# A change to a kernel

A Trainium2 kernel in raw Bass for eight cores. Each change is traced through the code before it is run; then its result is given, and at the end why.

## The inputs

The reference program's inputs, by name, type and shape, before any split over the cores:

~~~text
dense_ctx: float32 [512, 16]
ids: int32 [512, 39]
tbl_0: float32 [125000, 16]
tbl_1: float32 [1000, 16]
tbl_2: float32 [125000, 16]
tbl_3: float32 [125000, 16]
tbl_4: float32 [125000, 16]
tbl_5: float32 [125000, 16]
tbl_6: float32 [1250, 16]
tbl_7: float32 [1250, 16]
tbl_8: float32 [12500, 16]
tbl_9: float32 [1250, 16]
tbl_10: float32 [1000, 16]
tbl_11: float32 [12500, 16]
tbl_12: float32 [125000, 16]
tbl_13: float32 [125000, 16]
tbl_14: float32 [1000, 16]
tbl_15: float32 [1250, 16]
tbl_16: float32 [12500, 16]
tbl_17: float32 [1000, 16]
tbl_18: float32 [125000, 16]
tbl_19: float32 [12500, 16]
tbl_20: float32 [125000, 16]
tbl_21: float32 [125000, 16]
tbl_22: float32 [125000, 16]
tbl_23: float32 [125000, 16]
tbl_24: float32 [1000, 16]
tbl_25: float32 [125000, 16]
tbl_26: float32 [1000, 16]
tbl_27: float32 [12500, 16]
tbl_28: float32 [125000, 16]
tbl_29: float32 [12500, 16]
tbl_30: float32 [1250, 16]
tbl_31: float32 [1250, 16]
tbl_32: float32 [1000, 16]
tbl_33: float32 [1250, 16]
tbl_34: float32 [1250, 16]
tbl_35: float32 [12500, 16]
tbl_36: float32 [1250, 16]
tbl_37: float32 [12500, 16]
tbl_38: float32 [1250, 16]
W_top1: float32 [400, 512]
b_top1: float32 [512]
W_top2: float32 [512, 256]
b_top2: float32 [256]
W_top3: float32 [256, 1]
L0_rec_W0: float32 [128, 1521]
L0_rec_b0: float32 [128]
L0_rec_W1: float32 [128, 4992]
L0_rec_b1: float32 [128]
L0_rec_W2: float32 [128, 4992]
L0_rec_b2: float32 [128]
~~~

## The kernel

This version passes the check below. Parts that the changes do not touch are left out, as marked.

~~~python
from contextlib import ExitStack
import numpy as np
import concourse.bass as bass
from concourse import mybir
ALU = mybir.AluOpType
ACT = mybir.ActivationFunctionType
AX_X = mybir.AxisListType.X
F32 = mybir.dt.float32
F32R = mybir.dt.float32r
I32 = mybir.dt.int32
CORES = 8
P = 128
BANK = 512
BATCH, F, D = 512, 39, 16
H = 128
B = BATCH // CORES
TILE_B = P // D
TILES = B // TILE_B
SINGLES = 2
GATHERS = 3
GATHER_F = F // GATHERS
ROWS = TILE_B * GATHER_F
GROUP = P // F
GROUP_ROWS = GROUP * F
GROUPS = (TILES - SINGLES) // GROUP
GROUP_AT = SINGLES * GATHERS
NGATHER = GROUP_AT + GROUPS * TILE_B
UNITS = SINGLES + GROUPS
def unit_of(t):
    return t if t < SINGLES else SINGLES + (t - SINGLES) // GROUP
def tiles_of(u):
    first = u if u < SINGLES else SINGLES + (u - SINGLES) * GROUP
    return first, first + (1 if u < SINGLES else GROUP)
def gathers_of(u):
    first = u * GATHERS if u < SINGLES else GROUP_AT + (u - SINGLES) * TILE_B
    return first, first + (GATHERS if u < SINGLES else TILE_B)
NDELTA = (F + 1) // 2
PAIRS = NDELTA * F
CHUNK_DELTAS = P // F
PAIR_ROWS = CHUNK_DELTAS * F
PAIR_CHUNKS = -(-NDELTA // CHUNK_DELTAS)
PAD_PAIRS = PAIR_CHUNKS * PAIR_ROWS
QUAD_PARTS = [[(0, 2), (2, 4), (4, PAIR_CHUNKS)], [(0, 4), (4, PAIR_CHUNKS)]]
WRAPPED = F + NDELTA - 1
WRAPPED_ROWS = F + PAIR_CHUNKS * CHUNK_DELTAS - 1
JC = BANK // H
CHUNKS = -(-F // JC)
FIELDS = [list(range(c * JC, min(F, c * JC + JC))) for c in range(CHUNKS)]
VBANKS = 5
LAST_G2_BANK = (TILES * CHUNKS - VBANKS) % VBANKS
ACT_CHUNKS = [[1, 3, 5, 7, 9]] + [[1, 4, 6, 8]] * (TILES - 2) + [[0, 2, 4, 6]]
DVE_CHUNKS = [[c for c in range(CHUNKS) if c not in a] for a in ACT_CHUNKS]
NPROD = max(len(a) for a in ACT_CHUNKS)
G2_FIRST = 12
G2_FIELDS = [(0, G2_FIRST), (G2_FIRST, F + 1)]
FE = F + 1
K_TOP = 3
N1, N2 = 512, 256
M1, M2 = N1 // P, N2 // P
WIDE = 96
QUARTER = 32
QUARTERS = P // QUARTER
HALF_B = QUARTER
HALF_T = HALF_B // TILE_B
# ... lines 65 to 67 left out
NCOLS = COL_WT3 + M2
CONST_IDENT, CONST_TILE = 0, P
CONST_BSEL = CONST_TILE + TILE_B
CONST_JSEL = CONST_BSEL + TILE_B
CONST_FOLD = CONST_JSEL + GATHER_F
NCONST = CONST_FOLD + HALF_B
X0_AT = PAIR_CHUNKS * P
SIDE_X1, SIDE_G2 = 0, P
TURN_AT = 3
TURN_OUT_AT = 4
PAIR_PRODUCTS_AT = 2
FORM_AT = {(1, 1): 2, (3, 1): 3}
FIRST_AT = {(1, 3): 2, (1, 9): 3, (2, 4): 4, (3, 4): 5, (4, 4): 6, (5, 4): 7}
PRODUCTS_AT = {(1, 4): 2, (2, 0): 3, (2, 6): 4, (3, 6): 5, (4, 6): 6, (5, 6): 7}
G2_AT = {(2, 1): 0, (3, 1): 1, (4, 1): 2, (4, 9): 3, (5, 9): 4, (6, 9): 5, (7, 7): 6}
Z1_AT = 5
LAYER0_FROM = [5, 6] + [2] * (TILES - 2)
LAYER0_PARTS = [range(0, 3), range(3, 5), range(5, 7)]
SPREAD_IN = {2: 2, 4: 3}
Z3_TILE, Z3_AT = 6, 4
W1_AHEAD = [2] * 4 + [4] * (CHUNKS - 4)
LO_FIRST = 4
B1_AT = 4
WARM = [16, 4, 1, 0]
GATHER_STEPS = [0, 3, 6, TILE_B]
def parts_done(t, n):
    return sum(len(QUAD_PARTS[u]) for u in range(t)) + n
def x0_done(u):
    return 2 * min(u, SINGLES) + max(u - SINGLES, 0) + 1
def dve_chunk(t, c):
    return c in DVE_CHUNKS[t]
def sums_done(t, c):
    before = sum(len(FIELDS[x]) for u in range(t) for x in DVE_CHUNKS[u])
    return before + sum(len(FIELDS[x]) for x in DVE_CHUNKS[t] if x <= c)
def muls_done(t, k):
    before = sum(len(FIELDS[x]) for u in range(t) for x in ACT_CHUNKS[u])
    return before + sum(len(FIELDS[x]) for x in ACT_CHUNKS[t][:k + 1])
def partials_done(t, i):
    return sum(len(ACT_CHUNKS[u]) + 1 for u in range(t)) + i
def build_program():
    return bass.Bass("TRN2", target_bir_lowering=False)
def bass_dlrm(nc, table, index, consts, cols, w0, b1, w1, w2, dense, wt1_h, wt1_d, wt2_h, y):
    ctx = ExitStack()
    with ctx:
        def sb(name, shape, dt=F32):
            return ctx.enter_context(nc.sbuf_tensor(name, shape, dt))
        def sem(name):
            return ctx.enter_context(nc.semaphore(name))
# ... lines 116 to 128 left out
        spread = sb("spread", [P, TILES, TILE_B, FE])
# ... lines 130 to 132 left out
        x0_rows = nc.dram_tensor("x0_rows", (TILES - SINGLES, WRAPPED_ROWS, P), F32, kind="Internal").ap()
# ... lines 134 to 142 left out
        acc = sb("acc", [P, 2, 2 * H])
        prod = sb("prod", [P, 2, NPROD, JC * H])
        partial = sb("partial", [P, 2, JC * H])
        x2 = sb("x2", [P, 2, H])
        g2_flat = sb("g2_flat", [P, F * B + WIDE])
        g2_sb = g2_flat[:, 0:FE * B].rearrange("p (j b) -> p j b", b=B)
# ... lines 149 to 152 left out
        z1 = sb("z1", [P, WIDE])
        z3_parts = sb("z3_parts", [P, 2, H])
        z3 = sb("z3", [P, WIDE])
        dense_sb = sb("dense_sb", [D, WIDE])
        wt1 = sb("wt1", [P, K_TOP, N1])
        wt1_dense = sb("wt1_dense", [D, N1])
        wt2 = sb("wt2", [P, M1, N2])
        h1 = sb("h1", [P, M1, WIDE])
        h2 = sb("h2", [P, M2, WIDE])
        y_row = sb("y_row", [1, B])
        v = ctx.enter_context(nc.psum_tensor("v", [P, VBANKS, BANK], F32))
        quad_ps = ctx.enter_context(nc.psum_tensor("quad_ps", [P, 2 * BANK], F32))
        side = ctx.enter_context(nc.psum_tensor("side", [P, BANK], F32))
        x0_ps = [v[:, VBANKS - 1, 0:F] if u == 1 else quad_ps[:, X0_AT:X0_AT + GROUP_ROWS] for u in range(UNITS)]
        def quad_part_ps(t, a, b):
            if t == 0 and a < QUAD_PARTS[0][0][1]:
                return v[0:PAIR_ROWS, 1, a * P:b * P]
            return quad_ps[0:PAIR_ROWS, a * P:b * P]
        idle_ps = v[:, 0, 0:P]
        pair_first = quad_ps[0:PAIR_ROWS, BANK:BANK + P]
        x1_ps = [side[:, SIDE_X1:SIDE_X1 + P] if t < SINGLES else quad_ps[:, 0:P] for t in range(TILES)]
        g2_ps = [side[:, SIDE_G2:SIDE_G2 + TILE_B * FE]] * (TILES - 1) + [v[:, LAST_G2_BANK, 0:TILE_B * FE]]
        h1_ps = [quad_ps[:, (c // 2) * BANK + (c % 2) * WIDE:][:, 0:WIDE] for c in range(M1)]
        z3_parts_ps = [quad_ps[:, BANK:BANK + H], v[:, (LAST_G2_BANK + 1) % VBANKS, 0:H]]
        z3_ps = [quad_ps[:, BANK + H:BANK + H + HALF_B], side[:, 0:HALF_B]]
        h2_ps = [v[:, (LAST_G2_BANK + 2 + c) % VBANKS, 0:WIDE] for c in range(M2)]
        y_ps = v[0:1, (LAST_G2_BANK + 2 + M2) % VBANKS, 0:WIDE]
        s_index, s_const, s_cols, s_b1, s_w0 = (sem(n) for n in ("s_index", "s_const", "s_cols", "s_b1", "s_w0"))
        s_w1 = [sem(f"s_w1_{c}") for c in range(CHUNKS)]
        s_w2 = sem("s_w2")
        s_top, s_out = sem("s_top"), sem("s_out")
        s_field = [[sem(f"s_field{u}_{n}") for n in range(GATHERS)] for u in range(SINGLES)]
        s_gathered = [sem(f"s_gathered{u}") for u in range(SINGLES, UNITS)]
        s_x0_rows = [sem(f"s_x0_rows{t}") for t in range(SINGLES, TILES)]
        s_pairs = [sem(f"s_pairs{t}") for t in range(SINGLES, TILES)]
# ... lines 188 to 195 left out
        s_x0 = sem("s_x0")
        s_spread = sem("s_spread")
        s_spread_group = sem("s_spread_group")
        s_quad_t = sem("s_quad_t")
        s_quad_ps = sem("s_quad_ps")
        s_quad = sem("s_quad")
# ... lines 202 to 208 left out
        s_sum = sem("s_sum")
        s_mul = sem("s_mul")
        s_partial = sem("s_partial")
        s_x2 = sem("s_x2")
        s_g2_ps = sem("s_g2_ps")
        s_g2 = sem("s_g2")
        s_g2_last = sem("s_g2_last")
# ... lines 216 to 218 left out
        s_h1_ps, s_h2_ps, s_y_ps = sem("s_h1_ps"), sem("s_h2_ps"), sem("s_y_ps")
        s_h1_act, s_h1_dve, s_h2_act, s_h2_dve = (sem(n) for n in ("s_h1_act", "s_h1_dve", "s_h2_act", "s_h2_dve"))
        s_y = sem("s_y")
        def chunk_cols(c):
            return slice(FIELDS[c][0] * H, (FIELDS[c][-1] + 1) * H)
        block = ctx.enter_context(nc.Block())
        @block.sync
        def _(sp):
# ... lines 227 to 230 left out
            for c in range(CHUNKS):
# ... lines 232 to 235 left out
                sp.dma_start(w_raw[:, chunk_cols(c)], w1[:, chunk_cols(c)]).then_inc(s_w1[c], 16)
            def lay_w2(c):
                a, b = FIELDS[c][0] * H, (FIELDS[c + 1][-1] + 1) * H
                sp.dma_start(w2_sb[:, a:b], w2[:, a:b]).then_inc(s_w2, 16)
            def lay_rows(t):
                u = unit_of(t)
                row = (t - tiles_of(u)[0]) * F
                g, h = gathers_of(u)
                sp.wait_ge(s_gathered[u - SINGLES], 16 * TILE_B)
                for at, n in ((0, F), (F, WRAPPED_ROWS - F)):
                    sp.dma_start(x0_rows[t - SINGLES, at:at + n, :].rearrange("j (g d) -> j g d", d=D),
                                 emb[row:row + n, g:h, :]).then_inc(s_x0_rows[t - SINGLES], 16)
            def lay_pairs(t):
                rows = x0_rows[t - SINGLES, :, :]
                sp.wait_ge(s_x0_rows[t - SINGLES], 32)
                if t - 2 >= SINGLES:
                    sp.wait_ge(s_quad_rows, t - 1 - SINGLES)
                else:
                    sp.wait_ge(s_w0_sum, 1)
                for e in range(CHUNK_DELTAS):
                    second = bass.AP(tensor=rows.tensor, offset=rows.offset + e * P,
                                     ap=[[P, F], [CHUNK_DELTAS * P, PAIR_CHUNKS], [1, P]])
                    sp.dma_start(pair_second[e * F:(e + 1) * F, t % 2, :].rearrange("j (c p) -> j c p", p=P),
                                 second).then_inc(s_pairs[t - SINGLES], 16)
            for t in range(SINGLES, TILES):
                first, end = tiles_of(unit_of(t))
                if t == first:
                    lay_rows(t)
                lay_pairs(t)
                if t == first:
                    for other in range(first + 1, end):
                        lay_rows(other)
                if 2 * (t - SINGLES) < CHUNKS:
                    lay_w2(2 * (t - SINGLES))
            sp.wait_ge(s_zeros, 1)
            sp.dma_start(dense_sb[:, 0:B], dense).then_inc(s_top, 16)
            sp.dma_start(wt1_dense[:, :], wt1_d).then_inc(s_top, 16)
            sp.dma_start(wt1[:, :, :], wt1_h).then_inc(s_top, 16)
            sp.dma_start(wt2[:, :, :], wt2_h).then_inc(s_top, 16)
            sp.wait_ge(s_y, 1)
# ... lines 276 to 278 left out
        def _(pool):
            def gather(u, first=0, end=None):
                a, b = gathers_of(u)
                rows = ROWS if u < SINGLES else GROUP_ROWS
                for g in range(a + first, b if end is None else a + end):
                    nc.gpsimd.indirect_dma_start(
                        emb[0:rows, g, :], None, table,
                        bass.IndirectOffsetOnAxis(row_of[0:rows, g:g + 1], 0)).then_inc(
                            s_field[u][g - a] if u < SINGLES else s_gathered[u - SINGLES], 16)
            def spread_x0(t):
                pool.wait_ge(s_x0, x0_done(t))
                pool.wait_ge(s_ready, 1)
                nc.gpsimd.tensor_tensor(
                    spread[:, t, :, 0:F], tile_mask.unsqueeze(2).broadcast_to([P, TILE_B, F]),
                    x0[:, t, 0:F].unsqueeze(1).broadcast_to([P, TILE_B, F]), ALU.mult).then_inc(s_spread, 1)
            def sum_products(t):
                into, last = partial[:, t % 2, :], len(ACT_CHUNKS[t]) - 1
                for k in range(1, last + 1):
# ... lines 297 to 299 left out
                    elif t >= 2:
                        pool.wait_ge(s_x2, t - 1)
                    pool.wait_ge(s_mul, muls_done(t, k))
                    nc.gpsimd.tensor_tensor(into[:, 0:w], prod[:, t % 2, 0, 0:w] if k == 1 else into[:, 0:w],
                                            prod[:, t % 2, k, 0:w], ALU.add).then_inc(s_partial, 1)
                pool.wait_ge(s_partial, partials_done(t, last))
                nc.gpsimd.tensor_tensor(into[:, 0:2 * H], into[:, 0:2 * H], into[:, 2 * H:4 * H],
                                        ALU.add).then_inc(s_partial, 1)
            def finish_x2(t):
                into = partial[:, t % 2, :]
                pool.wait_ge(s_partial, partials_done(t, len(ACT_CHUNKS[t])))
                if t < TILES - 1:
                    pool.wait_ge(s_sum, sums_done(t, CHUNKS))
                    nc.gpsimd.tensor_tensor(into[:, 0:2 * H], into[:, 0:2 * H], acc[:, t % 2, :],
                                            ALU.add).then_inc(s_partial, 1)
                    pool.wait_ge(s_partial, partials_done(t + 1, 0))
                if t >= 2:
                    pool.wait_ge(s_g2_ps, t - 1)
                nc.gpsimd.tensor_tensor(x2[:, t % 2, :], into[:, 0:H], into[:, H:2 * H], ALU.add).then_inc(s_x2, 1)
            for one in (z1, z2, z3, dense_sb):
                nc.gpsimd.memset(one[:, B:WIDE], 0.0)
            for several in (h1, h2):
                ins = nc.gpsimd.memset(several[:, :, B:WIDE], 0.0)
            ins.then_inc(s_zeros, 1)
            pool.wait_ge(s_index, 16)
            nc.gpsimd.tensor_tensor(row_of[:, :], index_raw[:, 0, :], index_raw[:, 1, :], ALU.add).then_inc(s_row_of, 1)
# ... lines 326 to 339 left out
        def _(act):
            def w1_high(c):
                act.wait_ge(s_w1[c], 16)
                nc.scalar.activation(w1_hi[:, chunk_cols(c)], w_raw[:, chunk_cols(c)], ACT.Copy).then_inc(s_w1_hi, 1)
            def copy_x0(u):
                a, b = tiles_of(u)
                formed = x0_ps[u][:, 0:(b - a) * F].rearrange("p (t j) -> p t j", j=F)
                act.wait_ge(s_x0_ps, u + 1)
                nc.scalar.activation(x0[:, a:b, 0:F], formed, ACT.Copy).then_inc(s_x0, 1)
                if u < SINGLES:
                    nc.scalar.activation(x0[:, a:b, F:WRAPPED], formed[:, :, 0:WRAPPED - F], ACT.Copy).then_inc(s_x0, 1)
            def spread_part(u, n):
                a, b = tiles_of(u)
                if n == 0:
                    act.wait_ge(s_ready, 1)
                    act.wait_ge(s_x0, x0_done(u))
                nc.scalar.activation(spread[:, a:b, n, 0:F], x0[:, a:b, 0:F], ACT.Copy,
                                     scale=tile_mask[:, n:n + 1]).then_inc(s_spread_group, 1)
            def copy_quad(t):
                for part, (a, b) in enumerate(QUAD_PARTS[t]):
                    act.wait_ge(s_quad_ps, parts_done(t, part + 1))
                    nc.scalar.activation(quad[:, t % 2, a * P:b * P], quad_part_ps(t, a, b), ACT.Copy).then_inc(s_quad, 1)
            def x1_high(t):
                if t == 0:
                    act.wait_ge(s_cols, 16)
                act.wait_ge(s_x1_ps, t + 1)
                nc.scalar.activation(x1_hi[:, t, :], x1_ps[t], ACT.Identity,
                                     bias=col_sb[:, COL_B0:COL_B0 + 1]).then_inc(s_x1_hi, 1)
            def products(t, c):
                k = ACT_CHUNKS[t].index(c)
                act.wait_ge(s_v, t * CHUNKS + c + 1)
                if t >= 2 and k == 0:
                    act.wait_ge(s_x2, t - 1)
                for x, j in enumerate(FIELDS[c]):
                    nc.scalar.activation(prod[:, t % 2, k, x * H:(x + 1) * H],
                                         v[:, (t * CHUNKS + c) % VBANKS, x * H:(x + 1) * H],
                                         ACT.Copy, scale=x0[:, t, j:j + 1]).then_inc(s_mul, 1)
            def g2_out(t):
                act.wait_ge(s_g2_ps, t + 1)
                nc.scalar.activation(g2_sb[:, :, t * TILE_B:(t + 1) * TILE_B],
                                     g2_ps[t].rearrange("p (b j) -> p j b", b=TILE_B), ACT.Copy).then_inc(s_g2, 1)
            def z3_out(half):
                act.wait_ge(s_z3_parts_ps, half + 1)
                nc.scalar.activation(z3_parts[:, half, :], z3_parts_ps[half], ACT.Copy).then_inc(s_z3_parts, 1)
            def z3_full(half):
                act.wait_ge(s_z3_ps, half + 1)
                nc.scalar.activation(z3[:, half * HALF_B:(half + 1) * HALF_B], z3_ps[half], ACT.Identity,
                                     bias=b2_x16[:, 0:1]).then_inc(s_z3, 1)
            act.wait_ge(s_const, 16)
            nc.scalar.activation(choose[:, :, :, :], ident[0:GROUP_ROWS, 0:GROUP_ROWS].rearrange(
                "r (t j) -> r t j", j=F).unsqueeze(2).broadcast_to([GROUP_ROWS, GROUP, CHUNK_DELTAS, F]),
                ACT.Copy).then_inc(s_choose, 1)
            for c in range(2):
                w1_high(c)
            copy_x0(0)
            w1_high(2)
            copy_quad(0)
            w1_high(3)
            x1_high(0)
            copy_x0(1)
            nc.scalar.mul(b0_x16[:, :], col_sb[:, COL_B0:COL_B0 + 1], float(D)).then_inc(s_scaled, 1)
            nc.scalar.mul(b2_x16[:, :], col_sb[:, COL_B2:COL_B2 + 1], float(D)).then_inc(s_scaled, 1)
            for t in range(TILES):
                for c in range(CHUNKS):
                    if t == 0 and c + LO_FIRST < CHUNKS:
                        w1_high(c + LO_FIRST)
                    if c == TURN_OUT_AT and t + 1 < SINGLES:
# ... lines 407 to 411 left out
                    if c == LAYER0_FROM[t] + len(LAYER0_PARTS) and t + 1 < TILES:
                        x1_high(t + 1)
                    if not dve_chunk(t, c):
                        products(t, c)
                    if (t, c) in G2_AT:
                        g2_out(G2_AT[t, c])
                    if (t, c) == (Z3_TILE + 1, 1):
                        z3_out(0)
                    if (t, c) == (Z3_TILE + 1, 7):
                        z3_full(0)
                    if (t, c) == (TILES - 1, Z1_AT):
                        act.wait_ge(s_z1, TILES)
                        act.wait_ge(s_scaled, 2)
                        nc.scalar.activation(z1[:, 0:B], z1_raw[:, :], ACT.Identity,
                                             bias=b0_x16[:, 0:1]).then_inc(s_z1_full, 1)
            z3_out(1)
# ... lines 428 to 432 left out
            act.wait_ge(s_h2_ps, 1)
            nc.scalar.activation(h2[:, 0, 0:B], h2_ps[0][:, 0:B], ACT.Relu, bias=col_sb[:, COL_BT2:COL_BT2 + 1]).then_inc(s_h2_act, 1)
            act.wait_ge(s_y_ps, 1)
            nc.scalar.activation(y_row[:, :], y_ps[:, 0:B], ACT.Copy).then_inc(s_y, 1)
        @block.vector
        def _(dve):
            def w1_low(c):
                dve.wait_ge(s_w1_hi, c + 1)
                nc.vector.tensor_tensor(w1_lo[:, chunk_cols(c)], w_raw[:, chunk_cols(c)], w1_hi[:, chunk_cols(c)].bitcast(F32),
                                        ALU.subtract).then_inc(s_w1_lo, 1)
            def spread_emb(t):
                if t == 0:
                    dve.wait_ge(s_const, 16)
                for n in range(GATHERS):
                    dve.wait_ge(s_field[t][n], 16)
                    nc.vector.tensor_tensor(
                        emb_spread[:, t, n, :, :],
                        emb[0:ROWS, t * GATHERS + n, :].unsqueeze(1).broadcast_to([ROWS, TILE_B, D]),
                        sample_mask.unsqueeze(2).broadcast_to([ROWS, TILE_B, D]), ALU.mult).then_inc(s_emb_spread, 1)
            def pair_products(t):
                dve.wait_ge(s_x0, x0_done(t) + 1)
                one = x0[:, t, 0:F]
                for part in QUAD_PARTS[t]:
                    a, b = part[0] * CHUNK_DELTAS, min(part[1] * CHUNK_DELTAS, NDELTA)
                    shifted = bass.AP(tensor=one.tensor, offset=one.offset + a, ap=[one.ap[0], [1, b - a], [1, F]])
                    nc.vector.tensor_tensor(
                        quad_t[:, t % 2, a * F:b * F].rearrange("p (e j) -> p e j", j=F),
                        one.unsqueeze(1).broadcast_to([P, b - a, F]), shifted, ALU.mult).then_inc(s_quad_t, 1)
            def row_products(t):
                dve.wait_ge(s_pairs[t - SINGLES], 16 * CHUNK_DELTAS)
                dve.wait_ge(s_first, t - SINGLES + 1)
                dve.wait_ge(s_x1_ps, t - 1)
                nc.vector.tensor_tensor(
                    quad[:, t % 2, :].rearrange("q (c p) -> q c p", p=P),
                    pair_second[:, t % 2, :].rearrange("q (c p) -> q c p", p=P),
                    pair_first.unsqueeze(1).broadcast_to([PAIR_ROWS, PAIR_CHUNKS, P]),
                    ALU.mult).then_inc(s_quad_rows, 1)
            def x1_low(t):
                dve.wait_ge(s_x1_hi, t + 1)
                nc.vector.scalar_tensor_tensor(out=x1_lo[:, t, :], in0=x1_ps[t], scalar=col_sb[:, COL_B0:COL_B0 + 1],
                                               in1=x1_hi[:, t, :].bitcast(F32), op0=ALU.add,
                                               op1=ALU.subtract).then_inc(s_x1_lo, 1)
                nc.vector.tensor_reduce(z1_raw[:, t * TILE_B:(t + 1) * TILE_B],
                                        x1_ps[t].rearrange("p (b d) -> p b d", d=D), AX_X, ALU.add).then_inc(s_z1, 1)
            def sums(t, c):
                done = sums_done(t, c) - len(FIELDS[c])
                k = done - sums_done(t, -1)
                dve.wait_ge(s_v, t * CHUNKS + c + 1)
                if t == 0 and k == 0:
                    dve.wait_ge(s_b1, 16)
                if k == 0 and t >= 2:
                    dve.wait_ge(s_x2, t - 1)
                for x, j in enumerate(FIELDS[c]):
                    into = acc[:, t % 2, (k % 2) * H:(k % 2) * H + H]
                    term = v[:, (t * CHUNKS + c) % VBANKS, x * H:(x + 1) * H]
                    weight = x0[:, t, j:j + 1]
                    if k >= 2:
                        dve.wait_ge(s_sum, done - 1)
                    if k == 1:
                        nc.vector.tensor_scalar(into, term, weight, None, ALU.mult).then_inc(s_sum, 1)
                    else:
                        nc.vector.scalar_tensor_tensor(out=into, in0=term, scalar=weight,
                                                       in1=b1_row[:, :] if k == 0 else into,
                                                       op0=ALU.mult, op1=ALU.add).then_inc(s_sum, 1)
                    k += 1
                    done += 1
            for slot in range(2):
                nc.vector.memset(quad_t[:, slot, PAIRS:PAD_PAIRS], 0.0)
            dve.wait_ge(s_const, 16)
            nc.vector.tensor_copy(spread[:, :, :, F], tile_mask.unsqueeze(1).broadcast_to([P, TILES, TILE_B])).then_inc(s_ready, 1)
            dve.wait_ge(s_w0, 16)
            nc.vector.tensor_tensor(w0_sum[:, :], w0_raw[:, 0, :], w0_raw[:, 1, :], ALU.add).then_inc(s_w0_sum, 1)
            w1_low(0)
            spread_emb(0)
            w1_low(1)
            pair_products(0)
            w1_low(2)
            spread_emb(1)
            w1_low(3)
            x1_low(0)
            for t in range(TILES):
                for c in range(CHUNKS):
                    if t == 0 and c + LO_FIRST < CHUNKS:
                        w1_low(c + LO_FIRST)
                    if c == PAIR_PRODUCTS_AT and t + 1 < SINGLES:
                        pair_products(t + 1)
                    if dve_chunk(t, c):
                        sums(t, c)
                    if c == LAYER0_FROM[t] + len(LAYER0_PARTS) and t + 1 < TILES:
                        x1_low(t + 1)
                    if (t, c) in PRODUCTS_AT:
                        row_products(PRODUCTS_AT[t, c])
            t = TILES - 1
            dve.wait_ge(s_g2_ps, TILES)
            for n, (a, b) in enumerate(G2_FIELDS):
                nc.vector.tensor_copy(g2_sb[:, a:b, t * TILE_B:(t + 1) * TILE_B],
                                      g2_ps[t].rearrange("p (b j) -> p j b", b=TILE_B)[:, a:b, :]).then_inc(s_g2_last, 1)
            dve.wait_ge(s_h1_ps, 2)
            for c in range(M1 // 2, M1):
                nc.vector.tensor_scalar(h1[:, c, 0:B], h1_ps[c][:, 0:B], col_sb[:, COL_BT1 + c:COL_BT1 + c + 1], 0.0,
                                        ALU.add, ALU.max).then_inc(s_h1_dve, 1)
            dve.wait_ge(s_h2_ps, 2)
            nc.vector.tensor_scalar(h2[:, 1, 0:B], h2_ps[1][:, 0:B], col_sb[:, COL_BT2 + 1:COL_BT2 + 2], 0.0,
                                    ALU.add, ALU.max).then_inc(s_h2_dve, 1)
        @block.tensor
        def _(pe):
            def form_x0(u):
                a, b = tiles_of(u)
                if u >= SINGLES:
                    pe.wait_ge(s_quad, parts_done(SINGLES, 0))
                    pe.wait_ge(s_x0, x0_done(u) - 1)
                    if u > SINGLES:
                        pe.wait_ge(s_quad_rows, tiles_of(u)[0] - SINGLES)
                if u < SINGLES:
                    for n in range(GATHERS):
                        pe.wait_ge(s_emb_spread, u * GATHERS + n + 1)
                        ins = nc.tensor.matmul(x0_ps[u][:, n * GATHER_F:(n + 1) * GATHER_F],
                                               emb_spread[:, u, n, :, :].rearrange("r b d -> r (b d)"), field_select,
                                               start=True, stop=True)
                else:
                    g, h = gathers_of(u)
                    pe.wait_ge(s_gathered[u - SINGLES], 16 * TILE_B)
                    ins = nc.tensor.transpose(x0_ps[u], emb[:, g:h, :].rearrange("r g d -> r (g d)"),
                                              ident[0:GROUP_ROWS, 0:GROUP_ROWS])
                ins.then_inc(s_x0_ps, 1)
            def form_first(t):
                u = unit_of(t)
                pe.wait_ge(s_choose, 1)
                pe.wait_ge(s_x0, x0_done(u))
                if t > SINGLES:
                    pe.wait_ge(s_quad_rows, t - SINGLES)
                g, h = gathers_of(u)
                at = t - tiles_of(u)[0]
                nc.tensor.matmul(pair_first, choose[:, at, :, :].rearrange("r e j -> r (e j)"),
                                 emb[:, g:h, :].rearrange("r g d -> r (g d)"), start=True, stop=True).then_inc(s_first, 1)
            def turn_pairs(t):
                if t > 0:
                    pe.wait_ge(s_quad, parts_done(t, 0))
                    pe.wait_ge(s_x0, x0_done(t) + 1)
                for part, (a, b) in enumerate(QUAD_PARTS[t]):
                    pe.wait_ge(s_quad_t, parts_done(t, part + 1))
                    for c in range(a, b):
                        ins = nc.tensor.transpose(quad_part_ps(t, c, c + 1),
                                                  quad_t[:, t % 2, c * PAIR_ROWS:(c + 1) * PAIR_ROWS], ident)
                    ins.then_inc(s_quad_ps, 1)
            def layer0(t, chunks):
                if t == 0:
                    pe.wait_ge(s_w0_sum, 1)
                elif chunks[0] == 0:
                    if t == SINGLES:
                        pe.wait_ge(s_quad, parts_done(SINGLES, 0))
                    else:
                        pe.wait_ge(s_z1, t)
                for c in chunks:
                    if t < SINGLES:
                        pe.wait_ge(s_quad, parts_done(t, [c < b for a, b in QUAD_PARTS[t]].index(True) + 1))
                    else:
                        pe.wait_ge(s_quad_rows, t - SINGLES + 1)
                    ins = nc.tensor.matmul(x1_ps[t], w0_sum[:, c * H:(c + 1) * H], quad[:, t % 2, c * P:(c + 1) * P],
                                           start=(c == 0), stop=(c == PAIR_CHUNKS - 1))
                if chunks[-1] == PAIR_CHUNKS - 1:
                    ins.then_inc(s_x1_ps, 1)
            def layer1(t, c):
                g = t * CHUNKS + c
                if c == 0:
                    pe.wait_ge(s_x1_hi, t + 1)
                if t == 0:
                    pe.wait_ge(s_w1_lo, c + 1)
                if g == VBANKS - 1:
                    pe.wait_ge(s_x0, 4)
                if g >= VBANKS:
                    u, e = divmod(g - VBANKS, CHUNKS)
                    if dve_chunk(u, e):
                        pe.wait_ge(s_sum, sums_done(u, e))
                    else:
                        pe.wait_ge(s_mul, muls_done(u, ACT_CHUNKS[u].index(e)))
                out = v[:, g % VBANKS, 0:len(FIELDS[c]) * H]
                nc.tensor.matmul(out, x1_hi[:, t, :], w1_hi[:, chunk_cols(c)], start=True, stop=False)
                nc.tensor.matmul(out, x1_hi[:, t, :], w1_lo[:, chunk_cols(c)], start=False, stop=False)
                if c == 0:
                    pe.wait_ge(s_x1_lo, t + 1)
                nc.tensor.matmul(out, x1_lo[:, t, :], w1_hi[:, chunk_cols(c)], start=False, stop=True).then_inc(s_v, 1)
            def form_g2(t, terms=()):
                if t < SINGLES:
                    pe.wait_ge(s_spread, t + 1)
                else:
                    pe.wait_ge(s_spread_group, TILE_B * (unit_of(t) - SINGLES + 1))
                if t == 0:
                    pe.wait_ge(s_z1, SINGLES)
                elif t < TILES - 1:
                    pe.wait_ge(s_g2, t)
                over = spread[:, t, :, :].rearrange("p b j -> p (b j)")
                pe.wait_ge(s_x2, t + 1)
                for n, (term, added) in enumerate([(x2[:, t % 2, :], None), *terms]):
                    if added is not None:
                        pe.wait_ge(s_sum, added)
                    ins = nc.tensor.matmul(g2_ps[t], term, over, start=(n == 0), stop=(n == len(terms)))
                ins.then_inc(s_g2_ps, 1)
            def z3_terms(half, fields):
                for j in fields:
                    q = j % QUARTERS
                    ins = nc.tensor.matmul(z3_parts_ps[half][q * QUARTER:(q + 1) * QUARTER, :],
                                           g2_sb[:, j, half * HALF_B:(half + 1) * HALF_B], w2_sb[:, j * H:(j + 1) * H],
                                           start=(j < QUARTERS), stop=(j >= F - QUARTERS))
                if fields[-1] == F - 1:
                    ins.then_inc(s_z3_parts_ps, 1)
            def fold_z3(half):
                pe.wait_ge(s_z3_parts, half + 1)
                nc.tensor.matmul(z3_ps[half], z3_parts[:, half, :], parts_fold, start=True, stop=True).then_inc(s_z3_ps, 1)
            def keep_warm(n):
                for _ in range(n):
                    nc.tensor.matmul(idle_ps, ident, ident, start=True, stop=True)
            pe.wait_ge(s_const, 16)
            keep_warm(WARM[0])
            form_x0(0)
            keep_warm(WARM[1])
            turn_pairs(0)
            keep_warm(WARM[2])
            layer0(0, range(PAIR_CHUNKS))
            form_x0(1)
            keep_warm(WARM[3])
            for t in range(TILES):
                for c in range(CHUNKS):
                    layer1(t, c)
                    if c == TURN_AT and t + 1 < SINGLES:
                        turn_pairs(t + 1)
                    if 0 <= c - LAYER0_FROM[t] < len(LAYER0_PARTS) and t + 1 < TILES:
# ... lines 660 to 662 left out
                    if (t, c) in FIRST_AT:
                        form_first(FIRST_AT[t, c])
                    if (t, c) == (Z3_TILE, Z3_AT):
                        pe.wait_ge(s_w2, 16 * (CHUNKS // 2))
                        pe.wait_ge(s_g2, HALF_T)
                        pe.wait_ge(s_quad_rows, TILES - SINGLES)
                        z3_terms(0, range(F))
                    if (t, c) == (Z3_TILE + 1, 5):
                        fold_z3(0)
                    if (t, c) in G2_AT:
                        form_g2(G2_AT[t, c])
            def add_z2(chunks):
                for c in chunks:
                    nc.tensor.matmul(h1_ps[c], wt1[:, 1, c * P:(c + 1) * P], z2[:, :], start=False, stop=False,
                                     skip_group_check=True)
            pe.wait_ge(s_zeros, 1)
            pe.wait_ge(s_z1_full, 1)
            pe.wait_ge(s_top, 64)
            pe.wait_ge(s_z3, 1)
            for c in range(M1):
                nc.tensor.matmul(h1_ps[c], wt1[:, 0, c * P:(c + 1) * P], z1[:, :], start=(c % 2 == 0), stop=False,
                                 skip_group_check=True)
            for c in range(M1):
                nc.tensor.matmul(h1_ps[c], wt1_dense[:, c * P:(c + 1) * P], dense_sb[:, :], start=False, stop=False,
                                 skip_group_check=True)
            t, added = TILES - 1, sums_done(TILES - 1, CHUNKS)
            halves = [(added - sums_done(t, -1)) % 2, (added - sums_done(t, -1) + 1) % 2]
            pe.wait_ge(s_sum, sums_done(t, VBANKS + LAST_G2_BANK))
            form_g2(t, terms=[(acc[:, t % 2, h * H:(h + 1) * H], added - 1 + n) for n, h in enumerate(halves)])
            pe.wait_ge(s_mul, muls_done(TILES - 1, CHUNKS))
            pe.wait_ge(s_g2, TILES - 1)
            for n, (a, b) in enumerate(G2_FIELDS):
                pe.wait_ge(s_g2_last, n + 1)
                z3_terms(1, range(a, min(b, F)))
            add_z2(range(M1 // 2))
            fold_z3(1)
            add_z2(range(M1 // 2, M1))
            pe.wait_ge(s_z3, 2)
            for c in range(M1):
                ins = nc.tensor.matmul(h1_ps[c], wt1[:, 2, c * P:(c + 1) * P], z3[:, :], start=False, stop=True,
                                       skip_group_check=True)
                if c % 2 == 1:
                    ins.then_inc(s_h1_ps, 1)
            for c in range(M2):
                for k in range(M1):
                    if c == 0 and k < M1 // 2:
                        pe.wait_ge(s_h1_act, k + 1)
                    elif c == 0:
                        pe.wait_ge(s_h1_dve, k - M1 // 2 + 1)
                    ins = nc.tensor.matmul(h2_ps[c], wt2[:, k, c * P:(c + 1) * P], h1[:, k, :], start=(k == 0),
                                           stop=(k == M1 - 1))
                ins.then_inc(s_h2_ps, 1)
            for k in range(M2):
                pe.wait_ge(s_h2_dve if k else s_h2_act, 1)
                ins = nc.tensor.matmul(y_ps, col_sb[:, COL_WT3 + k:COL_WT3 + k + 1], h2[:, k, :], start=(k == 0),
                                       stop=(k == M2 - 1))
            ins.then_inc(s_y_ps, 1)
def constants():
    out = np.zeros((P, NCONST), np.float32)
    out[:, CONST_IDENT:CONST_IDENT + P] = np.eye(P, dtype=np.float32)
    for p in range(P):
        out[p, CONST_TILE + p // D] = 1.0
        out[p, CONST_FOLD + p % HALF_B] = 1.0
    for r in range(ROWS):
        out[r, CONST_BSEL + r // GATHER_F] = 1.0
        out[r, CONST_JSEL + r % GATHER_F] = 1.0
    return out
def gather_layout(fields):
    out = np.zeros((GROUP_ROWS, NGATHER), fields.dtype)
    singles = fields[:SINGLES * TILE_B].reshape(SINGLES, TILE_B, GATHERS, GATHER_F)
    out[:ROWS, :GROUP_AT] = singles.transpose(1, 3, 0, 2).reshape(ROWS, GROUP_AT)
    groups = fields[SINGLES * TILE_B:].reshape(GROUPS, GROUP, TILE_B, F)
    out[:, GROUP_AT:] = groups.transpose(1, 3, 0, 2).reshape(GROUP_ROWS, GROUPS * TILE_B)
    return out
def pair_layout(w):
    rows = np.zeros((PAD_PAIRS, H), np.float32)
    for q in range(PAIRS):
        delta, j = divmod(q, F)
        rows[q] = w[:, j, (j + delta) % F]
    return rows.reshape(PAIR_CHUNKS, PAIR_ROWS, H).transpose(1, 0, 2).reshape(PAIR_ROWS, PAIR_CHUNKS * H)
def columns(a):
    return np.asarray(a).reshape(-1, P).T
def kernel(**inputs):
# ... lines 746 to 748 left out
    def given(name, each):
        each = [np.ascontiguousarray(a) for a in each]
        for c in range(CORES):
            maps[c][f"in_{name}_dram"] = each[c % len(each)]
        return nc.dram_tensor(f"in_{name}_dram", each[0].shape, mybir.dt.from_np(each[0].dtype), kind="ExternalInput").ap()
# ... lines 754 to 768 left out
    wt1 = np.asarray(inputs["W_top1"])
    wt2 = np.asarray(inputs["W_top2"])
    y = nc.dram_tensor("out_y_dram", (1, B), F32, kind="ExternalOutput").ap()
# ... lines 772 to 780 left out
~~~

## The check

Each version is built for the chip and then run in the instruction-level simulator with its race detector on. The run must end, and the outputs must be finite and agree with the reference within bounds. A version can fail by a data race, a semaphore race, a deadlock, NaN or inf, wrong values, a read of memory that it has not written, or a refusal by the build. The simulator fills memory that was never written with NaN and refuses most reads of bytes that still belong to an earlier tile.

## Change 1, to the kernel above

~~~diff
--- before.py
+++ after.py
@@ -47,8 +47,11 @@
 CHUNKS = -(-F // JC)
 FIELDS = [list(range(c * JC, min(F, c * JC + JC))) for c in range(CHUNKS)]
 VBANKS = 5
-LAST_G2_BANK = (TILES * CHUNKS - VBANKS) % VBANKS
-ACT_CHUNKS = [[1, 3, 5, 7, 9]] + [[1, 4, 6, 8]] * (TILES - 2) + [[0, 2, 4, 6]]
+V_AT, SIDE_AT, QUAD_AT = [2, 3, 0, 1, 6], 4, [7, 5]
+LAST_G2_AT, STRIPS = 2, 4
+STRIP_B = TILE_B // STRIPS
+STRIP = P // STRIPS
+ACT_CHUNKS = [[1, 3, 5, 7, 9]] + [[2, 5, 8]] * 2 + [[1, 4, 6, 8]] * 4 + [[0, 2, 4]]
 DVE_CHUNKS = [[c for c in range(CHUNKS) if c not in a] for a in ACT_CHUNKS]
 NPROD = max(len(a) for a in ACT_CHUNKS)
 G2_FIRST = 12
@@ -71,17 +74,19 @@
 CONST_JSEL = CONST_BSEL + TILE_B
 CONST_FOLD = CONST_JSEL + GATHER_F
 NCONST = CONST_FOLD + HALF_B
-X0_AT = PAIR_CHUNKS * P
+X0_AT = (PAIR_CHUNKS - QUAD_PARTS[1][0][1]) * P
 SIDE_X1, SIDE_G2 = 0, P
-TURN_AT = 3
-TURN_OUT_AT = 4
-PAIR_PRODUCTS_AT = 2
-FORM_AT = {(1, 1): 2, (3, 1): 3}
-FIRST_AT = {(1, 3): 2, (1, 9): 3, (2, 4): 4, (3, 4): 5, (4, 4): 6, (5, 4): 7}
-PRODUCTS_AT = {(1, 4): 2, (2, 0): 3, (2, 6): 4, (3, 6): 5, (4, 6): 6, (5, 6): 7}
+SPREAD_EMB_AT = 0
+PAIR_PRODUCTS_AT = 3
+TURN_AT = 4
+TURN_OUT_AT = 5
+FORM_AT = {(0, 1): 1, (1, 1): 2, (3, 2): 3}
+FIRST_AT = {(1, 3): 2, (1, 9): 3, (2, 4): 4, (3, 5): 5, (4, 4): 6, (5, 4): 7}
+PRODUCTS_AT = {(1, 4): 2, (2, 0): 3, (2, 6): 4, (3, 7): 5, (4, 6): 6, (5, 6): 7}
 G2_AT = {(2, 1): 0, (3, 1): 1, (4, 1): 2, (4, 9): 3, (5, 9): 4, (6, 9): 5, (7, 7): 6}
 Z1_AT = 5
-LAYER0_FROM = [5, 6] + [2] * (TILES - 2)
+W2_AT = {4: (0, 2), 5: (4, 6, 8)}
+LAYER0_FROM = [6, 6] + [2] * (TILES - 2)
 LAYER0_PARTS = [range(0, 3), range(3, 5), range(5, 7)]
 SPREAD_IN = {2: 2, 4: 3}
 Z3_TILE, Z3_AT = 6, 4
@@ -89,7 +94,7 @@
 LO_FIRST = 4
 B1_AT = 4
 WARM = [16, 4, 1, 0]
-GATHER_STEPS = [0, 3, 6, TILE_B]
+GATHER_STEPS = [0, 4, TILE_B]
 def parts_done(t, n):
     return sum(len(QUAD_PARTS[u]) for u in range(t)) + n
 def x0_done(u):
@@ -160,23 +165,29 @@
         h1 = sb("h1", [P, M1, WIDE])
         h2 = sb("h2", [P, M2, WIDE])
         y_row = sb("y_row", [1, B])
-        v = ctx.enter_context(nc.psum_tensor("v", [P, VBANKS, BANK], F32))
-        quad_ps = ctx.enter_context(nc.psum_tensor("quad_ps", [P, 2 * BANK], F32))
-        side = ctx.enter_context(nc.psum_tensor("side", [P, BANK], F32))
-        x0_ps = [v[:, VBANKS - 1, 0:F] if u == 1 else quad_ps[:, X0_AT:X0_AT + GROUP_ROWS] for u in range(UNITS)]
+        ps = ctx.enter_context(nc.psum_tensor("ps", [P, 8, BANK], F32))
+        side = ps[:, SIDE_AT, :]
+        quad_ps = [ps[:, at, :] for at in QUAD_AT]
+        def v(g):
+            return ps[:, V_AT[g % VBANKS], :]
+        x0_ps = [quad_ps[1][:, X0_AT:X0_AT + GROUP_ROWS] for u in range(UNITS)]
         def quad_part_ps(t, a, b):
+            half = QUAD_PARTS[1][0][1]
             if t == 0 and a < QUAD_PARTS[0][0][1]:
-                return v[0:PAIR_ROWS, 1, a * P:b * P]
-            return quad_ps[0:PAIR_ROWS, a * P:b * P]
-        idle_ps = v[:, 0, 0:P]
-        pair_first = quad_ps[0:PAIR_ROWS, BANK:BANK + P]
-        x1_ps = [side[:, SIDE_X1:SIDE_X1 + P] if t < SINGLES else quad_ps[:, 0:P] for t in range(TILES)]
-        g2_ps = [side[:, SIDE_G2:SIDE_G2 + TILE_B * FE]] * (TILES - 1) + [v[:, LAST_G2_BANK, 0:TILE_B * FE]]
-        h1_ps = [quad_ps[:, (c // 2) * BANK + (c % 2) * WIDE:][:, 0:WIDE] for c in range(M1)]
-        z3_parts_ps = [quad_ps[:, BANK:BANK + H], v[:, (LAST_G2_BANK + 1) % VBANKS, 0:H]]
-        z3_ps = [quad_ps[:, BANK + H:BANK + H + HALF_B], side[:, 0:HALF_B]]
-        h2_ps = [v[:, (LAST_G2_BANK + 2 + c) % VBANKS, 0:WIDE] for c in range(M2)]
-        y_ps = v[0:1, (LAST_G2_BANK + 2 + M2) % VBANKS, 0:WIDE]
+                return v(1)[0:PAIR_ROWS, a * P:b * P]
+            if a < half:
+                return quad_ps[0][0:PAIR_ROWS, a * P:b * P]
+            return quad_ps[1][0:PAIR_ROWS, (a - half) * P:(b - half) * P]
+        idle_ps = v(0)[:, 0:P]
+        pair_first = quad_ps[1][0:PAIR_ROWS, 0:P]
+        x1_ps = [side[:, SIDE_X1:SIDE_X1 + P] if t < SINGLES else quad_ps[0][:, 0:P] for t in range(TILES)]
+        g2_ps = side[:, SIDE_G2:SIDE_G2 + TILE_B * FE]
+        g2_last_ps = ps[:, LAST_G2_AT:LAST_G2_AT + STRIPS, 0:STRIP_B * FE]
+        h1_ps = [(quad_ps[0] if c < M1 // 2 else v(2))[:, (c % 2) * WIDE:(c % 2 + 1) * WIDE] for c in range(M1)]
+        z3_parts_ps = [quad_ps[1][:, 0:H], v(3)[:, 0:H]]
+        z3_ps = [quad_ps[1][:, H:H + HALF_B], v(3)[:, H:H + HALF_B]]
+        h2_ps = [v(4)[:, 0:WIDE], side[:, 0:WIDE]]
+        y_ps = quad_ps[1][0:1, 0:WIDE]
         s_index, s_const, s_cols, s_b1, s_w0 = (sem(n) for n in ("s_index", "s_const", "s_cols", "s_b1", "s_w0"))
         s_w1 = [sem(f"s_w1_{c}") for c in range(CHUNKS)]
         s_w2 = sem("s_w2")
@@ -265,8 +276,8 @@
                 if t == first:
                     for other in range(first + 1, end):
                         lay_rows(other)
-                if 2 * (t - SINGLES) < CHUNKS:
-                    lay_w2(2 * (t - SINGLES))
+                for c in W2_AT.get(t, ()):
+                    lay_w2(c)
             sp.wait_ge(s_zeros, 1)
             sp.dma_start(dense_sb[:, 0:B], dense).then_inc(s_top, 16)
             sp.dma_start(wt1_dense[:, :], wt1_d).then_inc(s_top, 16)
@@ -372,12 +383,12 @@
                     act.wait_ge(s_x2, t - 1)
                 for x, j in enumerate(FIELDS[c]):
                     nc.scalar.activation(prod[:, t % 2, k, x * H:(x + 1) * H],
-                                         v[:, (t * CHUNKS + c) % VBANKS, x * H:(x + 1) * H],
+                                         v(t * CHUNKS + c)[:, x * H:(x + 1) * H],
                                          ACT.Copy, scale=x0[:, t, j:j + 1]).then_inc(s_mul, 1)
             def g2_out(t):
                 act.wait_ge(s_g2_ps, t + 1)
                 nc.scalar.activation(g2_sb[:, :, t * TILE_B:(t + 1) * TILE_B],
-                                     g2_ps[t].rearrange("p (b j) -> p j b", b=TILE_B), ACT.Copy).then_inc(s_g2, 1)
+                                     g2_ps.rearrange("p (b j) -> p j b", b=TILE_B), ACT.Copy).then_inc(s_g2, 1)
             def z3_out(half):
                 act.wait_ge(s_z3_parts_ps, half + 1)
                 nc.scalar.activation(z3_parts[:, half, :], z3_parts_ps[half], ACT.Copy).then_inc(s_z3_parts, 1)
@@ -396,7 +407,6 @@
             copy_quad(0)
             w1_high(3)
             x1_high(0)
-            copy_x0(1)
             nc.scalar.mul(b0_x16[:, :], col_sb[:, COL_B0:COL_B0 + 1], float(D)).then_inc(s_scaled, 1)
             nc.scalar.mul(b2_x16[:, :], col_sb[:, COL_B2:COL_B2 + 1], float(D)).then_inc(s_scaled, 1)
             for t in range(TILES):
@@ -415,9 +425,9 @@
                         products(t, c)
                     if (t, c) in G2_AT:
                         g2_out(G2_AT[t, c])
-                    if (t, c) == (Z3_TILE + 1, 1):
+                    if (t, c) == (Z3_TILE, 7):
                         z3_out(0)
-                    if (t, c) == (Z3_TILE + 1, 7):
+                    if (t, c) == (Z3_TILE, 9):
                         z3_full(0)
                     if (t, c) == (TILES - 1, Z1_AT):
                         act.wait_ge(s_z1, TILES)
@@ -484,7 +494,7 @@
                     dve.wait_ge(s_x2, t - 1)
                 for x, j in enumerate(FIELDS[c]):
                     into = acc[:, t % 2, (k % 2) * H:(k % 2) * H + H]
-                    term = v[:, (t * CHUNKS + c) % VBANKS, x * H:(x + 1) * H]
+                    term = v(t * CHUNKS + c)[:, x * H:(x + 1) * H]
                     weight = x0[:, t, j:j + 1]
                     if k >= 2:
                         dve.wait_ge(s_sum, done - 1)
@@ -507,13 +517,14 @@
             w1_low(1)
             pair_products(0)
             w1_low(2)
-            spread_emb(1)
             w1_low(3)
             x1_low(0)
             for t in range(TILES):
                 for c in range(CHUNKS):
                     if t == 0 and c + LO_FIRST < CHUNKS:
                         w1_low(c + LO_FIRST)
+                    if c == SPREAD_EMB_AT and t + 1 < SINGLES:
+                        spread_emb(t + 1)
                     if c == PAIR_PRODUCTS_AT and t + 1 < SINGLES:
                         pair_products(t + 1)
                     if dve_chunk(t, c):
@@ -525,8 +536,9 @@
             t = TILES - 1
             dve.wait_ge(s_g2_ps, TILES)
             for n, (a, b) in enumerate(G2_FIELDS):
-                nc.vector.tensor_copy(g2_sb[:, a:b, t * TILE_B:(t + 1) * TILE_B],
-                                      g2_ps[t].rearrange("p (b j) -> p j b", b=TILE_B)[:, a:b, :]).then_inc(s_g2_last, 1)
+                nc.vector.tensor_copy(
+                    g2_sb[:, a:b, t * TILE_B:(t + 1) * TILE_B].rearrange("p j (s b) -> p s j b", b=STRIP_B),
+                    g2_last_ps.rearrange("p s (b j) -> p s j b", b=STRIP_B)[:, :, a:b, :]).then_inc(s_g2_last, 1)
             dve.wait_ge(s_h1_ps, 2)
             for c in range(M1 // 2, M1):
                 nc.vector.tensor_scalar(h1[:, c, 0:B], h1_ps[c][:, 0:B], col_sb[:, COL_BT1 + c:COL_BT1 + c + 1], 0.0,
@@ -543,6 +555,8 @@
                     pe.wait_ge(s_x0, x0_done(u) - 1)
                     if u > SINGLES:
                         pe.wait_ge(s_quad_rows, tiles_of(u)[0] - SINGLES)
+                elif u > 0:
+                    pe.wait_ge(s_quad, parts_done(u, 0))
                 if u < SINGLES:
                     for n in range(GATHERS):
                         pe.wait_ge(s_emb_spread, u * GATHERS + n + 1)
@@ -598,36 +612,39 @@
                     pe.wait_ge(s_x1_hi, t + 1)
                 if t == 0:
                     pe.wait_ge(s_w1_lo, c + 1)
-                if g == VBANKS - 1:
-                    pe.wait_ge(s_x0, 4)
                 if g >= VBANKS:
                     u, e = divmod(g - VBANKS, CHUNKS)
                     if dve_chunk(u, e):
                         pe.wait_ge(s_sum, sums_done(u, e))
                     else:
                         pe.wait_ge(s_mul, muls_done(u, ACT_CHUNKS[u].index(e)))
-                out = v[:, g % VBANKS, 0:len(FIELDS[c]) * H]
+                out = v(g)[:, 0:len(FIELDS[c]) * H]
                 nc.tensor.matmul(out, x1_hi[:, t, :], w1_hi[:, chunk_cols(c)], start=True, stop=False)
                 nc.tensor.matmul(out, x1_hi[:, t, :], w1_lo[:, chunk_cols(c)], start=False, stop=False)
                 if c == 0:
                     pe.wait_ge(s_x1_lo, t + 1)
                 nc.tensor.matmul(out, x1_lo[:, t, :], w1_hi[:, chunk_cols(c)], start=False, stop=True).then_inc(s_v, 1)
-            def form_g2(t, terms=()):
+            def form_g2(t):
                 if t < SINGLES:
                     pe.wait_ge(s_spread, t + 1)
                 else:
                     pe.wait_ge(s_spread_group, TILE_B * (unit_of(t) - SINGLES + 1))
                 if t == 0:
                     pe.wait_ge(s_z1, SINGLES)
-                elif t < TILES - 1:
+                else:
                     pe.wait_ge(s_g2, t)
-                over = spread[:, t, :, :].rearrange("p b j -> p (b j)")
                 pe.wait_ge(s_x2, t + 1)
-                for n, (term, added) in enumerate([(x2[:, t % 2, :], None), *terms]):
-                    if added is not None:
-                        pe.wait_ge(s_sum, added)
-                    ins = nc.tensor.matmul(g2_ps[t], term, over, start=(n == 0), stop=(n == len(terms)))
-                ins.then_inc(s_g2_ps, 1)
+                nc.tensor.matmul(g2_ps, x2[:, t % 2, :], spread[:, t, :, :].rearrange("p b j -> p (b j)"),
+                                 start=True, stop=True).then_inc(s_g2_ps, 1)
+            def last_g2(term, first=False, last=False):
+                t = TILES - 1
+                for n in range(STRIPS):
+                    rows = slice(n * STRIP, (n + 1) * STRIP)
+                    ins = nc.tensor.matmul(
+                        g2_last_ps[:, n, :], term[rows, :],
+                        spread[rows, t, n * STRIP_B:(n + 1) * STRIP_B, :].rearrange("p b j -> p (b j)"),
+                        start=first, stop=last)
+                return ins
             def z3_terms(half, fields):
                 for j in fields:
                     q = j % QUARTERS
@@ -649,7 +666,6 @@
             turn_pairs(0)
             keep_warm(WARM[2])
             layer0(0, range(PAIR_CHUNKS))
-            form_x0(1)
             keep_warm(WARM[3])
             for t in range(TILES):
                 for c in range(CHUNKS):
@@ -667,7 +683,7 @@
                         pe.wait_ge(s_g2, HALF_T)
                         pe.wait_ge(s_quad_rows, TILES - SINGLES)
                         z3_terms(0, range(F))
-                    if (t, c) == (Z3_TILE + 1, 5):
+                    if (t, c) == (Z3_TILE, 8):
                         fold_z3(0)
                     if (t, c) in G2_AT:
                         form_g2(G2_AT[t, c])
@@ -679,17 +695,30 @@
             pe.wait_ge(s_z1_full, 1)
             pe.wait_ge(s_top, 64)
             pe.wait_ge(s_z3, 1)
-            for c in range(M1):
-                nc.tensor.matmul(h1_ps[c], wt1[:, 0, c * P:(c + 1) * P], z1[:, :], start=(c % 2 == 0), stop=False,
-                                 skip_group_check=True)
-            for c in range(M1):
-                nc.tensor.matmul(h1_ps[c], wt1_dense[:, c * P:(c + 1) * P], dense_sb[:, :], start=False, stop=False,
-                                 skip_group_check=True)
+            def add_dense(chunks):
+                for c in chunks:
+                    nc.tensor.matmul(h1_ps[c], wt1_dense[:, c * P:(c + 1) * P], dense_sb[:, :], start=False, stop=False,
+                                     skip_group_check=True)
+            def add_z1(chunks):
+                for c in chunks:
+                    nc.tensor.matmul(h1_ps[c], wt1[:, 0, c * P:(c + 1) * P], z1[:, :], start=(c % 2 == 0), stop=False,
+                                     skip_group_check=True)
+            add_z1(range(M1 // 2))
+            add_dense(range(M1 // 2))
+            pe.wait_ge(s_sum, sums_done(TILES - 1, 7))
+            add_z1(range(M1 // 2, M1))
             t, added = TILES - 1, sums_done(TILES - 1, CHUNKS)
-            halves = [(added - sums_done(t, -1)) % 2, (added - sums_done(t, -1) + 1) % 2]
-            pe.wait_ge(s_sum, sums_done(t, VBANKS + LAST_G2_BANK))
-            form_g2(t, terms=[(acc[:, t % 2, h * H:(h + 1) * H], added - 1 + n) for n, h in enumerate(halves)])
-            pe.wait_ge(s_mul, muls_done(TILES - 1, CHUNKS))
+            last_half = (added - sums_done(t, -1) - 1) % 2
+            pe.wait_ge(s_spread_group, TILE_B * GROUPS)
+            pe.wait_ge(s_g2, TILES - 1)
+            pe.wait_ge(s_mul, muls_done(t, len(ACT_CHUNKS[t]) - 1))
+            pe.wait_ge(s_sum, added - 1)
+            last_g2(acc[:, t % 2, (1 - last_half) * H:(2 - last_half) * H], first=True)
+            pe.wait_ge(s_x2, TILES)
+            last_g2(x2[:, t % 2, :])
+            pe.wait_ge(s_sum, added)
+            last_g2(acc[:, t % 2, last_half * H:(last_half + 1) * H], last=True).then_inc(s_g2_ps, 1)
+            add_dense(range(M1 // 2, M1))
             pe.wait_ge(s_g2, TILES - 1)
             for n, (a, b) in enumerate(G2_FIELDS):
                 pe.wait_ge(s_g2_last, n + 1)
~~~

### Trace

1. Hunks in order.
- Constants: `V_AT=[2,3,0,1,6]`, `SIDE_AT=4`, `QUAD_AT=[7,5]`. Ring slots 0..4 become banks 2,3,0,1,6. `ACT_CHUNKS` becomes `[2,5,8]` for tiles 1-2 and `[0,2,4]` for tile 7.
- `X0_AT`, the schedule tables (`FORM_AT` gains `(0,1): 1`), `W2_AT`, `LAYER0_FROM[0]`=6, `GATHER_STEPS`.
- One PSUM tensor `ps` replaces `v`, `quad_ps` and `side`; all PSUM views are rebuilt.
- SP: `lay_w2` moves to t=4 and t=5.
- ACT: `v(g)` views, single `g2_ps`, `copy_x0(1)` leaves the prelude, z3 steps move to tile 6.
- DVE: `spread_emb(1)` moves into the loop; the last G2 copy has four strips.
- PE: `form_x0(1)` moves and gains an `s_quad` wait; the `s_x0 >= 4` wait goes; `last_g2` is row-tiled; the tail is reordered.

2. Sizes. TILES=8, CHUNKS=10, PAIR_CHUNKS=7, GROUP=3, GROUPS=2. `ps` is 8 × 2 KiB, the whole 16 KiB, as 5+2+1 banks were. `X0_AT`=(7-4)*128=384, and 384+117=501 ≤ 512. Pair chunks 4..6 take columns 0..383 of bank 5; chunks 0..3 fill bank 7. Tile 0's first part is in `v(1)`, bank 3, 256 columns. All fit.

3. Does `form_x0(1)` overwrite live bytes of bank 5? `pe.wait_ge(s_quad, parts_done(u, 0))` is 3, all of tile 0's quad copies. x0(0) was read before `pair_products(0)`, which waits for `s_x0` 2. Bank 5 is idle at that point. The removed `s_x0 >= 4` wait guarded slot 4, where x0(1) used to live; bank 6 now holds only layer-1 output, so nothing remains for it to guard.

4. Does the moved x0(1) deadlock? The consumers of `FORM_AT` on PE and ACT are left out. With both at (0,1): DVE runs `spread_emb(1)` at (0,0) after `w1_low(4)`, which needs ACT's `w1_high(4)` at (0,0). PE finishes `layer1(0,1)`, waits for `s_emb_spread` 6 and forms x0(1). ACT copies it, bringing `s_x0` to 4. DVE's `pair_products(1)` at c=3 waits for 4; PE's `turn_pairs(1)` follows at (0,4), and ACT's `copy_quad(1)` at (0,5). Each wait points at an earlier place, so no cycle appears. `layer0(1)` runs at c=6,7,8 and `x1_high(1)`/`x1_low(1)` at c=9, within the ten chunks.

5. Later use of bank 5. `form_x0(2)` at (1,1) waits for `s_quad` 5 and `s_x0` 4; `form_first(2)` at (1,3) waits for `s_x0` 5. `form_x0(3)` at (3,2) waits for `s_quad_rows` 3, from `row_products(4)` at DVE (2,6). `form_first(5)` at (3,5) waits for `s_x0` 6; its reader is at (3,7), before `layer0(5)` at (4,2). Ordered.

6. New chunk split. Tile 1 has three products: `partials_done` counts len+1=4, made of two adds, one fold and the acc add. `NPROD` stays 5. Tile 7's ACT chunks all have four fields. `layer1` chooses `s_sum` or `s_mul` by `dve_chunk`, so slot reuse follows the lists. Part of `sum_products` is left out; its printed counts agree.

7. w2: `W2_AT` gives chunks 0,2,4,6,8, five DMAs, matching `16 * (CHUNKS // 2)`=80. The last are issued at t=5, after `s_quad_rows` 2, long before PE (6,4). That wait can be met.

8. z3 half 0. PE (6,4) writes bank 5 after `s_quad_rows` 6; `row_products(7)` is at (5,6). ACT `z3_out(0)` at (6,7), fold at PE (6,8), `z3_full(0)` at ACT (6,9): a forward chain. Is `b2_x16` still ordered? `z3_full(0)` now precedes `act.wait_ge(s_scaled, 2)` at (7,5), and writer and reader are both ACT. ACT waits for `s_z3_ps`, which PE increments after waiting for `s_z3_parts`, incremented by a later ACT instruction than the `mul`. The Trainium skill states that ScalarE's queue is strict FIFO, so that completion lies behind the `mul`. The kernel already relies on such coverage: the `quad_t` pad memsets carry no increment, and PE reads them through `s_quad_t` of a later DVE instruction. The edge therefore exists without the direct wait.

9. `last_g2` arithmetic. STRIP_B=2, STRIP=32, D=16: partitions 32n..32n+31 carry samples 2n and 2n+1. `tile_mask` makes spread zero elsewhere for those samples, so dropping the other 96 rows is exact, and column F carries the mask too. Output is [128, 80] in bank 2+n. Tile 7 has 27 DVE sums, k=0..26; `last_half`=26%2=0. Half 1 is complete at `added-1`, half 0 at `added`; x2 omits acc for tile 7. Three terms, each once; start on the first, stop on the last.

10. Is row tiling legal? The Trainium skill's tensor engine page allows operand starts 0/32/64/96, and its PSUM page warns that different row tiles must not write one bank. Each strip has its own bank, 2, 3, 4 or 5, and repeats keep that bank. MATMULs finish in program order, so the increment on the last strip covers all twelve.

11. Are banks 2..5 free? Bank 2 held chunk 5 and bank 3 chunk 6, both DVE, covered by `s_sum >= added-1`. Bank 4 held g2(6), covered by `s_g2 >= 7`. Bank 5 held z3 half 0, covered by `s_z3 >= 1`. DVE may still read chunk 9, which is in bank 6. `h1_ps[2:4]` in bank 0 starts after `sums_done(7,7)`; DVE then reads bank 1. `h1_ps[0:2]` in bank 7 follows `s_z1_full`, hence all x1 reads. Only c=0 and c=2 set start, one per bank, so neighbouring columns overwrite first and add later.

12. Last G2 copy. Input is p, s(step 512), j(1), b(40); output is p, s(2), j(64), b(1): three free dims, one PSUM input. Sample 7*8+2s+b matches step 9. While DVE copies fields 12..39 from banks 2..5, PE runs `z3_terms` into bank 1. `s_g2_ps` reaches 8 from seven `form_g2` calls plus `last_g2`.

13. Tail. z3 half 1 and its fold share bank 1; the fold waits for ACT's copy, and `add_z2` meanwhile uses bank 7, then bank 0. ACT then reads bank 7 and DVE bank 0 while h2 goes to banks 6 and 4; y goes to bank 5 after the G2 copies. No engine pair meets in a bank.

14. Left out: pool's use of `GATHER_STEPS` and the two `FORM_AT` consumers; no printed line contradicts the new tables. The riskiest new access is the four-bank row-tiled accumulation, closed by `pe.wait_ge(s_sum, added - 1)`, `s_g2`, `s_z3` and one bank per strip; next is the `b2_x16` read, closed through `s_z3_ps`. The forecast is a pass.

Verdict before the run: it passes the check (chance of passing: 82 in 100).

### Result

The version passed the check. It also gave the right result on a Trainium2 chip.

## Why change 1 passed

A near version failed with a data race:

~~~text
PsumBankConflict: PSUM bank conflict (core 0): Activation READ(ps) and the earlier PE WRITE(ps) both use PSUM bank 7, partitions 0-31, and nothing orders them: the earlier instruction is PE instruction #460 and engine Activation is only synchronized with PE instructions through #458.
Prior Instruction I-1822 :  PE Matmult out=[dt.float32@ps_set+3872:[[4096, 128], [1, 96]]] in=[dt.float32@z3_set:[[96, 128], [1, 96]], dt.float32@wt1_set+1408:[[1536, 128], [1, 128]]] start_tensor_calc=False stop_tensor_calc=True tile_size=(128, 128) tile_position=(0, 0)  update:S[s_h1_ps]++1
[cut]
~~~

From that version to this one:

~~~diff
--- before.py
+++ after.py
@@ -184,7 +184,7 @@
         g2_ps = side[:, SIDE_G2:SIDE_G2 + TILE_B * FE]
         g2_last_ps = ps[:, LAST_G2_AT:LAST_G2_AT + STRIPS, 0:STRIP_B * FE]
-        h1_ps = [quad_ps[0][:, c * WIDE:(c + 1) * WIDE] for c in range(M1)]
-        z3_parts_ps = [quad_ps[1][:, 0:H], v(2)[:, 0:H]]
-        z3_ps = [quad_ps[1][:, H:H + HALF_B], v(3)[:, 0:HALF_B]]
+        h1_ps = [(quad_ps[0] if c < M1 // 2 else v(2))[:, (c % 2) * WIDE:(c % 2 + 1) * WIDE] for c in range(M1)]
+        z3_parts_ps = [quad_ps[1][:, 0:H], v(3)[:, 0:H]]
+        z3_ps = [quad_ps[1][:, H:H + HALF_B], v(3)[:, H:H + HALF_B]]
         h2_ps = [v(4)[:, 0:WIDE], side[:, 0:WIDE]]
         y_ps = quad_ps[1][0:1, 0:WIDE]
@@ -696,12 +696,16 @@
             pe.wait_ge(s_top, 64)
             pe.wait_ge(s_z3, 1)
-            for c in range(M1):
-                nc.tensor.matmul(h1_ps[c], wt1[:, 0, c * P:(c + 1) * P], z1[:, :], start=(c == 0), stop=False,
-                                 skip_group_check=True)
             def add_dense(chunks):
                 for c in chunks:
                     nc.tensor.matmul(h1_ps[c], wt1_dense[:, c * P:(c + 1) * P], dense_sb[:, :], start=False, stop=False,
                                      skip_group_check=True)
+            def add_z1(chunks):
+                for c in chunks:
+                    nc.tensor.matmul(h1_ps[c], wt1[:, 0, c * P:(c + 1) * P], z1[:, :], start=(c % 2 == 0), stop=False,
+                                     skip_group_check=True)
+            add_z1(range(M1 // 2))
             add_dense(range(M1 // 2))
+            pe.wait_ge(s_sum, sums_done(TILES - 1, 7))
+            add_z1(range(M1 // 2, M1))
             t, added = TILES - 1, sums_done(TILES - 1, CHUNKS)
             last_half = (added - sums_done(t, -1) - 1) % 2
~~~

The change could most easily have broken in the top layer, where ACT reads `h1_ps[0:2]` while PE still writes `h1_ps[2:4]`. `s_h1_ps` is incremented after c=1 and after c=3, so the first count lets a reader start before the c=2 and c=3 matmuls.

The near version put all four chunks in `quad_ps[0]`, bank 7. The message's PE write starts at 3872 = 7*512 + 3*96, which is c=3, PE #460. ACT was ordered only through #458, likely c=1. The ACT instruction is cut from the message and its code is left out; it is likely the read of chunks 0 or 1.

The rule, from the message and the skill's PSUM page: two engines on one bank and quadrant need an order, even at disjoint columns.

Here `(quad_ps[0] if c < M1 // 2 else v(2))` puts c=2,3 in `V_AT[2]` = bank 0. Three lines make that bank usable. `pe.wait_ge(s_sum, sums_done(TILES - 1, 7))` ends the DVE reads of chunk 7 (77 % 5 = 2). `start=(c % 2 == 0)` begins accumulation in each bank. `z3_parts_ps` leaves `v(2)` for `v(3)`. The earlier passing kernel was protected by its own split, `(c // 2) * BANK`.

The trace in hindsight. The forecast was right. Steps 11 and 13 decided it: `h1_ps[2:4]` in bank 0 after `sums_done(7,7)`, then ACT on bank 7 and DVE on bank 0.

Step 3 is false in "bank 6 now holds only layer-1 output": `h2_ps[0]` is `v(4)`, also bank 6, as step 13 itself says. The removed wait is still not needed.

Step 14's list of left-out lines, "pool's use of `GATHER_STEPS` and the two `FORM_AT` consumers", is short: step 13's ACT reads of h1, the `layer0` calls and `copy_quad(1)` in step 4, and part of `sum_products` in step 6 are also not printed.

The pass settles the `b2_x16` order and the four-strip accumulation for the simulator; the right chip result is separate support.

To carry over. When PSUM views are moved between banks, check for each semaphore count that releases a reader part-way whether the producer's remaining writes still fall in the bank being read; a newly borrowed bank needs its new writes ordered after its last reader (here by a wait on `s_sum`), and its own starting matmul unless, as the skill's PSUM page allows, the `has_written` bits of the columns it uses are already clear, or it is memset to 0 and no matmul there sets start.
